# A change to a kernel

A Trainium2 kernel in raw Bass. Each change is traced through the code before it is run; then its result is given, and at the end why.

## The inputs

From the reference program:

~~~python
kernel_name = 'mk_macaron_d1_jaxref_r4_1f1334'
~~~

The reference program's inputs, by name, type and shape:

~~~text
L0_attn_x: float32 [8, 1024, 256]
L0_attn_Wa: float32 [256, 64]
L0_attn_ba: float32 [64]
L0_attn_Wb: float32 [256, 64]
L0_attn_bb: float32 [64]
L0_attn_Wc: float32 [256, 64]
L0_attn_bc: float32 [64]
L0_attn_Wd: float32 [256, 256]
L0_attn_bd: float32 [256]
L0_attn_Wy: float32 [64, 256]
L0_attn_by: float32 [256]
L0_ffn_ln_gamma: float32 [256]
L0_ffn_ln_beta: float32 [256]
L0_ffn_fc1_q: int32 [256, 1024]
L0_ffn_fc1_scales: float32 [2, 1024]
L0_ffn_fc1_bias: float32 [1024]
L0_ffn_fc2_q: int32 [1024, 256]
L0_ffn_fc2_scales: float32 [8, 256]
L0_ffn_fc2_bias: float32 [256]
~~~

## The kernel

This version passes the check below. Parts that the changes do not touch are left out, as marked.

~~~python
from contextlib import ExitStack
import concourse.bass as bass
from concourse import mybir
ALU = mybir.AluOpType
ACT = mybir.ActivationFunctionType
AX = mybir.AxisListType
F32 = mybir.dt.float32
F32R = mybir.dt.float32r
I32 = mybir.dt.int32
P = 128
TILE = 512
SUB = TILE // P
LAG = 4
WIDE = 4096.0
EPS = 1e-5
ZERO_POINT = 128.0
def macaron_kernel(nc, x, wa, ba, wb, bb, wc, bc, wd, bd, wy, by, gamma, beta,
                   q1, s1, b1, q2, s2, b2, out):
    B, S, D = x.shape
    N = wa.shape[1]
    F = q1.shape[1]
    NT = B * S // TILE
    KC = D // P
    FC = F // P
    PAIRS = (NT - 6) // 2
    NATIVE = 2
    SPLIT = FC - NATIVE
    SUMS = SPLIT + 1
    BANKS = (((1, 1, 2, 1, 0, 2, 1, 0), (0, 0, 0, 2, 1, 0, 2, 1)),
             ((2, 2, 1, 2, 0, 1, 2, 0), (0, 0, 0, 1, 2, 0, 1, 2)))
    STATISTICS_AT = (4, 5)
    RESIDUAL_AT = 1
    RSQRT_AT = 2
    NORMALISE_AT = ((6, 7), (5, 6), (5, 6))
    TURN_AT = ((4, 5), (1, 3), (0, 2))
    TURN_OUT_AT = ((((0, 0), 5), ((0, 1), 5), ((1, 0), 6), ((1, 1), 6)),
                   (((0, 0), 2), ((0, 1), 3), ((1, 0), 4), ((1, 1), 4)),
                   (((0, 0), 1), ((0, 1), 2), ((1, 0), 2), ((1, 1), 3)))
    LOWER_PART_AT = ((6, 7), (4, 5), (3, 4))
    WARM_UP = (20, 10)
    TURN_BACK_AT = (5, 6)
    ADD_AT = (5, 6)
    assert KC == 2 and 2 * N == P and S == 2 * TILE and FC == 8 and NT % 2 == 0
    assert s1.shape[0] == KC and s2.shape[0] == FC
    x_view = x.rearrange("b s d -> (b s) d").rearrange("(t a p) d -> p t a d", p=P, a=SUB)
    out_view = out.rearrange("b s d -> (b s) d").rearrange("(t a p) d -> p t a d", p=P, a=SUB)
    R_S1, R_B1 = 0, KC * FC
    R_S2 = R_B1 + FC
    R_B2 = R_S2 + FC * KC
    R_GAMMA = R_B2 + KC
    R_BETA = R_GAMMA + KC
    R_AB = R_BETA + KC
    R_C = R_AB + 1
    ROWS = R_C + 1
    with ExitStack() as ctx:
        def sb(name, shape, dt=F32):
            return ctx.enter_context(nc.sbuf_tensor(name, shape, dt))
        def sem(name):
            return ctx.enter_context(nc.semaphore(name))
# ... lines 60 to 62 left out
        q1_sb = sb("q1_sb", [P, KC, F], F32R)
# ... lines 64 to 66 left out
        w2_full = sb("w2_full", [P, NATIVE, D])
# ... lines 68 to 71 left out
        wc_parts = sb("wc_parts", [P, KC, 2, N], F32R)
        wy_hi = sb("wy_hi", [P, D], F32R)
        wy_lo = sb("wy_lo", [P, D], F32R)
        bias_parts = sb("bias_parts", [P, 2, D], F32R)
        ones = sb("ones", [P, P], F32R)
        rows = sb("rows", [ROWS, P])
        cols = sb("cols", [P, ROWS])
        ident = sb("ident", [P, P])
# ... lines 80 to 100 left out
        s2_wide = z_acc[:, 0, :, :].rearrange("p k n -> p (k n)")[:, 0:NATIVE * D].rearrange(
            "p (g d) -> p g d", g=NATIVE)
# ... lines 103 to 111 left out
        bias_raw = sb("bias_raw", [P, 2, D])
        wy_raw = sb("wy_raw", [P, D])
        wc_raw = sb("wc_raw", [P, KC, N])
        ps_fc1 = ctx.enter_context(nc.psum_tensor("ps_fc1", [P, 2, KC, TILE], F32))
        ps_z = ctx.enter_context(nc.psum_tensor("ps_z", [P, 3, TILE], F32))
        ps_tr = ctx.enter_context(nc.psum_tensor("ps_tr", [P, TILE], F32))
# ... lines 118 to 120 left out
        ps_c = ps_z[:, 1, :]
        ps_mix = ps_fc1
        x_loaded = [sem("x_loaded_even"), sem("x_loaded_odd")]
        x_half_loaded = sem("x_half_loaded")
        rows_zero = sem("rows_zero")
        rows_loaded = sem("rows_loaded")
        mixer_rows_loaded = sem("mixer_rows_loaded")
        q1_loaded = [sem(f"q1_loaded{k}") for k in range(KC)]
        q2_loaded = [sem(f"q2_loaded{k}") for k in range(KC)]
        mixer_loaded = sem("mixer_loaded")
        ident_zero = sem("ident_zero")
        consts_ready = sem("consts_ready")
        rows_turned = sem("rows_turned")
        cols_ready = sem("cols_ready")
        q1_ready = sem("q1_ready")
        q2_ready = sem("q2_ready")
        s2_loaded = sem("s2_loaded")
        w2_int_ready = sem("w2_int_ready")
        w2_ready = sem("w2_ready")
# ... lines 140 to 145 left out
        mixer_rounded = sem("mixer_rounded")
        mixer_ready = sem("mixer_ready")
# ... lines 148 to 153 left out
        xhat_ready = sem("xhat_ready")
# ... lines 155 to 184 left out
        def col(r):
            return cols[:, r:r + 1]
        def wait(eng, signal, count):
            if type(count) is not int or count > 0:
                eng.wait_ge(signal, count)
        def native(g):
            return g < NATIVE
        def added_after(g):
            return max(g - NATIVE + 2, 1)
        def split_count(ff, g):
            return SPLIT * ff + (g - NATIVE)
        def split_slot(g, par):
            return (g - NATIVE + SPLIT * par) % 4
        def slot_free(step, g):
            return 2 * step - (6 if g - 4 >= NATIVE else 2 * (FC - SPLIT) + 6)
        def bank_of(g, n, par):
            return ps_z[:, BANKS[par][n][g], :]
        def filled_before(bank, g, n, ff, par):
            here = [(j, m) for j in range(FC) for m in range(KC)]
            before = here[:here.index((g, n))] if g < FC else here
            for back, uses, p in ((0, before, par), (1, here, 1 - par)):
                for j, m in reversed(uses):
                    if BANKS[p][m][j] == bank:
                        return m, SUMS * (ff - back) + added_after(j)
        def mix_bank(t, par, half):
            if type(t) is int and t == NT - 1:
                return ps_z[:, half, :]
            return ps_mix[:, par, half, :]
        halves = (range(0, SUB // 2), range(SUB // 2, SUB))
        q2_halves = (slice(0, FC // 2), slice(FC // 2, FC))
        def over_tiles(eng, tile):
            tile(0, 0, 0, 3)
            tile(1, 1, 1, 3)
            with eng.Fori(0, PAIRS) as i:
                tile(2 * i + 2, 0, 2, 3)
                tile(2 * i + 3, 1, 2, 3)
            for behind in (3, 2, 1, 0):
                tile(NT - 1 - behind, 1 - behind % 2, 2, behind)
        def each_tile(tile):
            for t in range(NT):
                tile(t, t % 2, min(t, 2), min(NT - 1 - t, 3))
        block = ctx.enter_context(nc.Block())
        @block.sync
        def _(sp):
            sp.dma_start(resid[:, 0, 0:2, :], x_view[:, 0, 0:2, :]).then_inc(x_half_loaded, 16)
            sp.dma_start(resid[:, 0, 2:4, :], x_view[:, 0, 2:4, :]).then_inc(x_loaded[0], 16)
            for k in range(KC):
                sp.dma_start(q1_int[:, k, :], q1[k * P:(k + 1) * P, :]).then_inc(q1_loaded[k], 16)
            q2_view = q2.rearrange("(g p) d -> p g d", p=P)
            for k, part in enumerate(q2_halves):
                sp.dma_start(q2_int[:, part, :], q2_view[:, part, :]).then_inc(q2_loaded[k], 16)
            sp.dma_start(s2_wide, s2[0:NATIVE, :].rearrange("(o g) d -> o g d", o=1).broadcast_to(
                [P, NATIVE, D])).then_inc(s2_loaded, 16)
            sp.dma_start(resid[:, 1, :, :], x_view[:, 1, :, :]).then_inc(x_loaded[1], 16)
            for par in range(2):
                sp.wait_ge(x_loaded[par], 16)
                sp.dma_start(resid[:, 2 + par, :, :], x_view[:, 2 + par, :, :]).then_inc(x_loaded[par], 16)
            for dst, src in ((wab_sb[:, :, 0:N], wa), (wab_sb[:, :, N:2 * N], wb), (wc_raw[:, :, :], wc),
                             (wd_sb[:, :, :], wd)):
                sp.dma_start(dst, src.rearrange("(k p) n -> p k n", p=P)).then_inc(mixer_loaded, 16)
            sp.wait_ge(raw_zero, 1)
            for at in (0, N):
                sp.dma_start(wy_raw[at:at + N, :], wy).then_inc(mixer_loaded, 16)
            for at in (0, 32):
                for i, v in enumerate((by, bd)):
                    bias = v.rearrange("(a b n) -> a b n", a=1, b=1).broadcast_to([1, 2, D])
                    sp.dma_start(bias_raw[at + i:at + i + 1, :, :], bias).then_inc(mixer_loaded, 16)
            with sp.Fori(0, NT // 2 - 2) as i:
                for par in range(2):
                    sp.wait_ge(x_loaded[par], 16 * i + 32)
                    sp.dma_start(resid[:, 2 * i + (4 + par), :, :],
                                 x_view[:, 2 * i + (4 + par), :, :]).then_inc(x_loaded[par], 16)
            with sp.Fori(0, NT - 1) as t:
                sp.wait_ge(ffn_added, 2 * t + (2 * NT + 2))
                sp.dma_start(out_view[:, t, :, :], resid[:, t, :, :]).then_inc(stored, 16)
            for half in range(2):
                blocks = slice(2 * half, 2 * half + 2)
                sp.wait_ge(ffn_added, 4 * NT - 1 + half)
                sp.dma_start(out_view[:, NT - 1, blocks, :], resid[:, NT - 1, blocks, :]).then_inc(stored, 16)
            sp.wait_ge(stored, 16 * NT + 16)
        @block.gpsimd
        def _(pool):
            nc.gpsimd.memset(rows[:, :], 0.0).then_inc(rows_zero, 1)
            nc.gpsimd.memset(ident[:, :], 0.0).then_inc(ident_zero, 1)
            pool.wait_ge(ident_zero, 1)
            nc.gpsimd.affine_select(out=ident[:, :], in_=ident[:, :], compare_op=ALU.not_equal, fill=1.0,
                                    base=0, pattern=[[-1, P]], channel_multiplier=1).then_inc(consts_ready, 1)
            pool.wait_ge(consts_ready, 1)
            nc.gpsimd.memset(minus_half[:, :, :], -0.5).then_inc(consts_ready, 1)
            pool.wait_ge(consts_ready, 2)
            nc.gpsimd.memset(bias_raw[:, :, :], 0.0).then_inc(raw_zero, 1)
            for v, r, at in ((ba, R_AB, 0), (bb, R_AB, N), (bc, R_C, N)):
                pool.dma_start(rows[r:r + 1, at:at + N],
                               v.rearrange("(a n) -> a n", a=1)).then_inc(mixer_rows_loaded, 16)
            def rsqrt(ln, twice):
                pool.wait_ge(aggr_done, ln + 1)
                wait(pool, xhat_ready, ln)
                n = 2 if twice else 1
                if twice:
                    nc.gpsimd.tensor_scalar(var_terms[:, 0, :], mean_var[:, :, 1], 1.0 + EPS, EPS * EPS,
                                            ALU.mult, ALU.add)
                    nc.gpsimd.tensor_scalar(var_terms[:, 1, :], mean_var[:, :, 1], 4.0, 4.0 * EPS,
                                            ALU.mult, ALU.add)
                else:
                    nc.gpsimd.tensor_scalar(var_terms[:, 0, :], mean_var[:, :, 1], 1.0, EPS, ALU.mult, ALU.add)
                nc.gpsimd.tensor_scalar(neg_mean[:, :], mean_var[:, :, 0], -1.0, 0.0, ALU.mult,
                                        ALU.add).then_inc(terms_ready, 1)
                pool.wait_ge(terms_ready, ln + 1)
                nc.gpsimd.tensor_tensor(rstd[:, 0:n, :], var_terms[:, 0:n, :], minus_half[:, 0:n, :],
                                        ALU.pow).then_inc(rstd_ready, 1)
                pool.wait_ge(rstd_ready, ln + 1)
                if twice:
                    nc.gpsimd.tensor_scalar(res_scale[:, :], rstd[:, 1, :], 1.0, 1.0, ALU.mult, ALU.add)
                means = neg_mean[:, :].rearrange("p (o a) -> p o a", o=1).broadcast_to([P, n, SUB])
                nc.gpsimd.tensor_tensor(shift[:, 0:n, :], rstd[:, 0:n, :], means, ALU.mult).then_inc(shift_ready, 1)
            def normalise(ln, t, blocks=range(SUB)):
                if blocks[0] == 0:
                    pool.wait_ge(shift_ready, ln + 1)
                    wait(pool, turned, 2 * ln)
                for a in blocks:
                    last = nc.gpsimd.tensor_scalar(xhat[:, a, :], resid[:, t, a, :], rstd[:, 0, a:a + 1],
                                                   shift[:, 0, a:a + 1], ALU.mult, ALU.add)
                if blocks[-1] == SUB - 1 or ln == 0:
                    last.then_inc(xhat_ready, 1)
            def residual(ln, t, blocks=range(SUB)):
                if blocks[0] == 0:
                    pool.wait_ge(xhat_ready, ln + 1)
                    if ln == 0:
                        pool.wait_ge(xhat_half_ready, 1)
                for a in blocks:
                    last = nc.gpsimd.tensor_scalar(resid[:, t, a, :], resid[:, t, a, :], res_scale[:, a:a + 1],
                                                   shift[:, 1, a:a + 1], ALU.mult, ALU.add)
                if blocks[-1] == SUB - 1:
                    last.then_inc(resid_scaled, 1)
            def h_low(ln, ff, par, c):
                pool.wait_ge(h_hi_ready, 2 * ff + (c + 1))
                wait(pool, fc1_done, FC * ff - FC)
                nc.gpsimd.tensor_tensor(h_lo[:, par, c, :], h_full[:, c, :], h_hi[:, par, c, :].bitcast(F32),
                                        ALU.subtract).then_inc(h_ready, 1)
            def g_low(ff, g, par):
                if native(g):
                    return
                step, slot = FC * ff + g, split_slot(g, par)
                pool.wait_ge(g_hi_ready, step + 1)
                wait(pool, fc2_done, slot_free(step, g))
                nc.gpsimd.tensor_tensor(g_lo[:, slot, :], g_full[:, g % 2, :], g_hi[:, slot, :].bitcast(F32),
                                        ALU.subtract).then_inc(g_ready, 1)
            def xn_low(t, par, c):
                pool.wait_ge(turned_out, 2 * t + (2 * NT + c + 1))
                nc.gpsimd.tensor_tensor(xn_lo[:, par, c, :], xn[:, par, c, :], xn_hi[:, par, c, :].bitcast(F32),
                                        ALU.subtract).then_inc(xn_ready, 1)
            def cs_low(t, par):
                pool.wait_ge(cs_hi_ready, t + 1)
                if t == NT - 2:
                    pool.wait_ge(resid_scaled, NT + 1)
                elif t == NT - 1:
                    pool.wait_ge(h_ready, 2 * NT + 2)
                else:
                    pool.wait_ge(xn_ready, 2 * t + 4)
                nc.gpsimd.tensor_tensor(cs_parts[N:2 * N, par, :], cs_full, cs_parts[0:N, par, :].bitcast(F32),
                                        ALU.subtract).then_inc(cs_lo_ready, 1)
                pool.wait_ge(cs_lo_ready, t + 1)
            def feed_forward(ff0, ln0):
                def tile(t, par, before, behind):
                    ff, ln = t + ff0, t + ln0
                    lower_at, normalise_at = LOWER_PART_AT[before], NORMALISE_AT[before]
                    for f in range(FC):
                        if f >= 1:
                            g_low(ff, f - 1, par)
                        elif before:
                            g_low(ff - 1, FC - 1, 1 - par)
                        else:
                            rsqrt(ln0 + 1, True)
                            normalise(ln0 + 1, 1)
                        if f in lower_at:
                            if behind >= 1:
                                h_low(ln + 1, ff + 1, 1 - par, lower_at.index(f))
                            elif ff0 == 0:
                                xn_low(0, 0, lower_at.index(f))
                        if behind >= 2 or ff0 == 0:
                            t2, twice = (t + 2, True) if behind >= 2 else (1 - behind, False)
                            if f == RSQRT_AT:
                                rsqrt(ln + 2, twice)
                            if f in normalise_at:
                                normalise(ln + 2, t2, halves[normalise_at.index(f)])
                        if behind >= 1 and f == RESIDUAL_AT:
                            residual(ln + 1, t + 1)
                if ff0 == 0:
                    rsqrt(ln0, True)
                    normalise(ln0, 0, halves[0])
                    residual(ln0, 0)
                    for c in range(KC):
                        h_low(ln0, ff0, 0, c)
                    pool.wait_ge(s2_loaded, 16)
                    pool.wait_ge(w2_int_ready, 1)
                    nc.gpsimd.tensor_tensor(w2_full[:, :, :], w2_full[:, :, :], s2_wide,
                                            ALU.mult).then_inc(w2_ready, 1)
                each_tile(tile)
                g_low(ff0 + NT - 1, FC - 1, 1)
            feed_forward(0, 0)
            def mixer_tile(t, par, before, behind):
                if before:
                    cs_low(t - 1, 1 - par)
# ... lines 388 to 400 left out
        def _(act):
# ... lines 402 to 404 left out
                     (s2.rearrange("g (n p) -> (g n) p", p=P), R_S2, FC * KC),
                     (b2.rearrange("(n p) -> n p", p=P), R_B2, KC),
                     (gamma.rearrange("(k p) -> k p", p=P), R_GAMMA, KC),
                     (beta.rearrange("(k p) -> k p", p=P), R_BETA, KC)]
            for src, r, n in small:
                act.dma_start(rows[r:r + n, :], src).then_inc(rows_loaded, 16)
            act.wait_ge(consts_ready, 2)
            nc.scalar.activation(silu_table[:, :], minus_half[:, 0, 0:1], ACT.Silu)
            act.wait_ge(rows_turned, 1)
            nc.scalar.activation(cols[:, :], ps_tr2[:, 0:ROWS], ACT.Copy).then_inc(cols_ready, 1)
            for k in range(KC):
                act.wait_ge(q1_loaded[k], 16)
                nc.scalar.activation(q1_sb[:, k, :], q1_int[:, k, :], ACT.Copy,
                                     bias=-ZERO_POINT).then_inc(q1_ready, 1)
            act.wait_ge(cols_ready, 1)
            def affine(ln, ff, par, c, outs=(0, 1), bank=ps_tr):
                if 0 in outs:
                    act.wait_ge(turned, 2 * ln + (c + 1))
                    wait(act, h_ready, 2 * ff + (c - 1))
                    nc.scalar.activation(h_full[:, c, :], bank[:, :], ACT.Identity, bias=col(R_BETA + c),
                                         scale=col(R_GAMMA + c)).then_inc(turned_out, 1)
                if 1 in outs:
                    act.wait_ge(turned_out, 2 * ln + (c + 1))
                    wait(act, fc1_done, FC * ff - FC)
                    nc.scalar.activation(h_hi[:, par, c, :], h_full[:, c, :], ACT.Copy).then_inc(h_hi_ready, 1)
            def normalise(ln, t, blocks, signal):
                act.wait_ge(shift_ready, ln + 1)
                wait(act, turned, 2 * ln)
                for a in blocks:
                    last = nc.scalar.activation(xhat[:, a, :], resid[:, t, a, :], ACT.Identity,
                                                bias=shift[:, 0, a:a + 1], scale=rstd[:, 0, a:a + 1])
                last.then_inc(signal, 1)
            def first_group(step, f):
                act.wait_ge(fc1_done, step + 1)
                wait(act, y_ready, step - 1)
                nc.scalar.activation(u_sb[:, f % 2, :], ps_fc1[:, f % 2, 0, :], ACT.Identity,
                                     bias=col(R_B1 + f), scale=col(R_S1 + f)).then_inc(u_ready, 1)
            def first_sum(ff, par):
                for n in range(KC):
                    act.wait_ge(fc2_done, 2 * (FC * ff + (NATIVE - 1)) + (n + 1))
                    wait(act, back_done, 2 * ff - 2)
                    nc.scalar.activation(z_acc[:, par, n, :], bank_of(NATIVE - 1, n, par), ACT.Identity,
                                         bias=col(R_B2 + n)).then_inc(z_added[n], 1)
# ... lines 448 to 459 left out
            def turn_out(t, par, c, outs=(0, 1), bank=ps_tr):
                if 0 in outs:
                    act.wait_ge(turned, 2 * t + (2 * NT + c + 1))
                    nc.scalar.activation(xn[:, par, c, :], bank[:, :], ACT.Copy)
                if 1 in outs:
                    if type(t) is int and t < 2:
                        act.wait_ge(fc1_done, FC * (NT - 1 + t))
                    nc.scalar.activation(xn_hi[:, par, c, :], bank[:, :], ACT.Copy).then_inc(turned_out, 1)
            def feed_forward(ff0, ln0):
                def tile(t, par, before, behind):
                    ff, ln = t + ff0, t + ln0
                    for f in range(FC):
                        first_group(FC * ff + f, f)
                        if f >= 1:
                            silu(ff, f - 1, par)
                        elif before:
                            silu(ff - 1, FC - 1, 1 - par)
                        for (c, rounded), at in TURN_OUT_AT[before]:
                            if at != f:
                                continue
                            if behind:
                                affine(ln + 1, ff + 1, 1 - par, c, (rounded,))
                            elif ff0 == 0:
                                turn_out(0, 0, c, (rounded,))
                        if f - LAG == NATIVE - 1:
                            first_sum(ff, par)
                if ff0 == 0:
                    normalise(ln0, 0, halves[1], xhat_half_ready)
                    for c in range(KC):
                        affine(ln0, ff0, 0, c, bank=(ps_tr, ps_tr2)[c])
                    for k in range(KC):
                        act.wait_ge(q2_loaded[k], 16)
                    nc.scalar.activation(w2_full[:, :, :], q2_int[:, 0:NATIVE, :], ACT.Copy,
                                         bias=-ZERO_POINT).then_inc(w2_int_ready, 1)
                    nc.scalar.activation(q2_sb[:, :, :], q2_int[:, NATIVE:FC, :], ACT.Copy,
                                         bias=-ZERO_POINT).then_inc(q2_ready, 1)
                over_tiles(act, tile)
                silu(ff0 + NT - 1, FC - 1, 1)
            feed_forward(0, 0)
            def mixer_tile(t, par, before, behind):
                act.wait_ge(ab_done, t + 1)
                nc.scalar.activation(a_sb[:, par, :], ps_ab[0:N, :], ACT.Sigmoid,
                                     bias=cols[0:N, R_AB:R_AB + 1]).then_inc(a_ready, 1)
                nc.scalar.activation(b_sb[:, par, :], ps_ab[N:2 * N, :], ACT.Identity,
                                     bias=cols[N:2 * N, R_AB:R_AB + 1]).then_inc(b_ready, 1)
                act.wait_ge(c_done, t + 1)
                nc.scalar.activation(c_part, ps_c[N:2 * N, :], ACT.Identity,
                                     bias=cols[N:2 * N, R_C:R_C + 1]).then_inc(c_part_ready, 1)
                for c in range(KC) if before else ():
                    if behind:
# ... lines 510 to 519 left out
                wait(act, mix_done, 2 * t - 2)
                nc.scalar.activation(cs_parts[0:N, par, :], cs_full, ACT.Copy).then_inc(cs_hi_ready, 1)
            for c in range(KC):
                turn_out(1, 1, c)
# ... lines 524 to 526 left out
        def _(dve):
            def statistics(t, blocks=range(SUB)):
                for a in blocks:
                    last = nc.vector.bn_stats(stats[:, a, :], resid[:, t, a, :])
                if blocks[-1] == SUB - 1:
                    last.then_inc(stats_done, 1)
            def variance(ln):
                dve.wait_ge(stats_done, ln + 1)
                wait(dve, terms_ready, ln)
                nc.vector.memset(wait_holder[:, :], 0.0)
                for a in range(SUB):
                    last = nc.vector.bn_aggr(mean_var[:, a, :], stats[:, a, :])
                last.then_inc(aggr_done, 1)
            def second_group(step, f):
                dve.wait_ge(u_ready, step + 1)
                wait(dve, g_hi_ready, step - 3)
                nc.vector.scalar_tensor_tensor(out=y_sb[:, f % 4, :], in0=ps_fc1[:, f % 2, 1, :],
                                               scalar=col(R_S1 + FC + f), in1=u_sb[:, f % 2, :],
                                               op0=ALU.mult, op1=ALU.add).then_inc(y_ready, 1)
            def add_group(ff, g, par, parts=range(KC)):
                for n in parts if not native(g) else ():
                    dve.wait_ge(fc2_done, 2 * (FC * ff + g) + (n + 1))
                    dve.wait_ge(z_added[n], SUMS * ff + (added_after(g) - 1))
                    z = z_acc[:, par, n, :]
                    nc.vector.scalar_tensor_tensor(out=z, in0=bank_of(g, n, par), scalar=col(R_S2 + KC * g + n),
                                                   in1=z, op0=ALU.mult, op1=ALU.add).then_inc(z_added[n], 1)
            def add_ffn(ff, t, half, bank=back_banks[0]):
                dve.wait_ge(back_done, 2 * ff + (half + 1))
                dve.wait_ge(resid_scaled, ff + 1)
                part = resid[:, t, 2 * half:2 * half + 2, :]
                nc.vector.scalar_tensor_tensor(out=part, in0=bank.rearrange("p (a d) -> p a d", a=2),
                                               scalar=0.25, in1=part, op0=ALU.mult,
                                               op1=ALU.add).then_inc(ffn_added, 1)
            def feed_forward(ff0, ln0):
                def tile(t, par, before, behind):
                    ff, ln = t + ff0, t + ln0
                    for f in range(FC):
                        here = f >= LAG
                        group = (ff if here else ff - 1, (f - LAG) % FC, par if here else 1 - par)
                        if before or here:
                            add_group(*group, range(1))
                        second_group(FC * ff + f, f)
                        if before or here:
                            add_group(*group, range(1, KC))
                        if ff0 and not before and f == 1:
                            for half in range(2):
                                add_mixer(NT - 1, 1, half)
                        if ff0 == 0 and f == STATISTICS_AT[0]:
                            prepare_mixer(behind)
                        if not before and f == 3:
                            if ff0 == 0:
                                dve.wait_ge(x_loaded[0], 32)
                            statistics(2)
                            variance(ln0 + 2)
                        if (behind >= 3 or ff0 == 0) and f in STATISTICS_AT:
                            if behind >= 3 and ff0 == 0 and f == STATISTICS_AT[0]:
                                dve.wait_ge(x_loaded[1 - par], 8 * t + (32 if par == 0 else 40))
                            if not before and f == STATISTICS_AT[0]:
                                dve.wait_ge(aggr_done, ln0 + 3)
                            statistics(t + 3 if behind >= 3 else 2 - behind, halves[STATISTICS_AT.index(f)])
                            if f == STATISTICS_AT[1]:
                                variance(ln + 3)
                        if before and f in ADD_AT:
                            add_ffn(ff - 1, t - 1, ADD_AT.index(f))
                if ff0 == 0:
                    dve.wait_ge(consts_ready, 1)
                    nc.vector.tensor_scalar(ones[:, :], ident[:, :], 0.0, 1.0, ALU.mult, ALU.add)
                    dve.wait_ge(x_half_loaded, 16)
                    statistics(0, halves[0])
                    dve.wait_ge(x_loaded[0], 16)
                    statistics(0, halves[1])
                    variance(ln0)
                    for k in range(KC):
                        largest_of(k, q1_int[:, k, :], q1_loaded[k])
                    for k, part in enumerate(q2_halves):
                        largest_of(KC + k, q2_int[:, part, :].rearrange("p g d -> p (g d)"), q2_loaded[k])
                    find_width()
                    dve.wait_ge(x_loaded[1], 16)
                    statistics(1)
                    variance(ln0 + 1)
                over_tiles(dve, tile)
                end = ff0 + NT
                for f in range(LAG):
                    add_group(end - 1, FC + f - LAG, 1)
                for half in range(2):
                    add_ffn(end - 1, NT - 1, half, back_banks[half if ff0 else 0])
            def prepare_mixer(behind):
                if behind == 3:
                    return
                if behind == 2:
                    dve.wait_ge(mixer_loaded, 16 * 10)
                    nc.vector.tensor_copy(wc_parts[:, :, 0, :], wc_raw[:, :, :])
                    nc.vector.tensor_copy(wy_hi[:, :], wy_raw[:, :])
                    nc.vector.tensor_copy(bias_parts[:, :, :], bias_raw[:, :, :]).then_inc(mixer_rounded, 1)
                    return
                dve.wait_ge(mixer_rounded, 1)
                if behind == 1:
                    nc.vector.tensor_tensor(wc_parts[:, :, 1, :], wc_raw[:, :, :],
                                            wc_parts[:, :, 0, :].bitcast(F32), ALU.subtract)
                    nc.vector.tensor_tensor(wy_lo[:, :], wy_raw[:, :], wy_hi[:, :].bitcast(F32), ALU.subtract)
                    return
                nc.vector.tensor_tensor(bias_parts[32:34, :, :], bias_raw[32:34, :, :],
                                        bias_parts[32:34, :, :].bitcast(F32),
                                        ALU.subtract).then_inc(mixer_ready, 1)
            def add_mixer(t, par, half):
                dve.wait_ge(mix_done, 2 * t + (half + 1))
                part = resid[:, t, 2 * half:2 * half + 2, :]
                nc.vector.tensor_tensor(part, mix_bank(t, par, half).rearrange("p (a d) -> p a d", a=2), part,
                                        ALU.add).then_inc(mix_added, 1)
            def largest_of(i, q, loaded):
                dve.wait_ge(loaded, 16)
                nc.vector.tensor_reduce(out=largest[:, i:i + 1], in_=q, axis=AX.X, op=ALU.max,
                                        apply_absolute_value=True).then_inc(largest_found, 1)
            def find_width():
                dve.wait_ge(largest_found, 4)
# ... lines 642 to 651 left out
                with dve.If(wide > 0):
                    dve.wait_ge(q1_ready, KC)
                    dve.wait_ge(q2_ready, 1)
                    dve.wait_ge(w2_int_ready, 1)
                    chunks = [(q1_low[:, k, :], q1_sb[:, k, :], q1_int[:, k, :]) for k in range(KC)]
                    chunks += [(q2_low[:, :, :], q2_sb[:, :, :], q2_int[:, NATIVE:FC, :])]
                    for i, (low, high, whole) in enumerate(chunks):
# ... lines 659 to 661 left out
                        nc.vector.tensor_tensor(low, whole.bitcast(F32), high.bitcast(F32),
                                                ALU.subtract).then_inc(wide_ready, 1)
            feed_forward(0, 0)
            def scan(t, par):
                dve.wait_ge(b_ready, t + 1)
                nc.vector.scalar_tensor_tensor(out=drive[:, par, :], in0=a_sb[:, par, :], scalar=1.0,
                                               in1=b_sb[:, par, :], op0=ALU.subtract,
                                               op1=ALU.mult).then_inc(drive_ready, 1)
                dve.wait_ge(drive_ready, t + 1)
                nc.vector.tensor_tensor_scan(state[:, par, :], a_sb[:, par, :], drive[:, par, :],
                                             state[:, 0, TILE - 1:TILE] if par else 0.0,
                                             ALU.mult, ALU.subtract).then_inc(state_ready, 1)
            def mixer_tile(t, par, before, behind):
                twice = behind < 2
# ... lines 676 to 681 left out
                dve.wait_ge(c_part_ready, t + 1)
                nc.vector.tensor_tensor(c_sum, ps_c[0:N, :], c_part, ALU.add).then_inc(c_sum_ready, 1)
                if not before:
                    scan(t, par)
# ... lines 686 to 690 left out
                wait(dve, cs_lo_ready, t)
                nc.vector.tensor_tensor(cs_full, c_sb[:, par, :], state[:, par, :], ALU.mult).then_inc(cs_ready, 1)
            over_tiles(dve, mixer_tile)
            feed_forward(NT, 2 * NT)
        @block.tensor
        def _(pe):
            pe.wait_ge(consts_ready, 1)
            pe.wait_ge(rows_loaded, 16 * 6)
            pe.wait_ge(mixer_rows_loaded, 16 * 3)
            nc.tensor.transpose(ps_tr2[:, 0:ROWS], rows[:, :], ident[0:ROWS, 0:ROWS]).then_inc(rows_turned, 1)
            def turn(ln, c, bank=ps_tr, banks=1):
                pe.wait_ge(xhat_ready, ln + 1)
                wait(pe, turned_out, 2 * ln + (c - banks + 1))
                for a in range(SUB):
                    last = nc.tensor.transpose(bank[:, a * P:(a + 1) * P], xhat[:, a, c * P:(c + 1) * P],
                                               ident[:, :])
                last.then_inc(turned, 1)
            def products(out, pairs, start=True, stop=True):
                for i, (w, v) in enumerate(pairs):
                    last = nc.tensor.matmul(out, w, v, start=start and i == 0, stop=stop and i == len(pairs) - 1)
                return last
            def fc1(step, ff, f, par):
                if f == 0:
                    pe.wait_ge(h_ready, 2 * ff + 2)
                wait(pe, y_ready, step - 1)
                for k in range(KC):
                    last = products(ps_fc1[:, f % 2, k, :],
                                    [(w[:, k, f * P:(f + 1) * P], h[:, par, k, :])
                                     for w in q1_parts for h in (h_hi, h_lo)])
                last.then_inc(fc1_done, 1)
            def fc2(ff, g, par):
                if native(g):
                    if type(ff) is int and ff == 0 and g == 0:
                        pe.wait_ge(w2_ready, 1)
                    pe.wait_ge(g_hi_ready, FC * ff + (g + 1))
                else:
                    pe.wait_ge(g_ready, split_count(ff, g) + 1)
                for n in range(KC):
                    if g == 0 or not native(g):
                        chunk, count = filled_before(BANKS[par][n][g], g, n, ff, par)
                        wait(pe, z_added[chunk], count)
                    at = slice(n * P, (n + 1) * P)
                    if native(g):
                        last = nc.tensor.matmul(bank_of(g, n, par), w2_full[:, g, at], g_native[:, g, :],
                                                start=g == 0, stop=g == NATIVE - 1)
                    else:
                        last = products(bank_of(g, n, par), [(w[:, g - NATIVE, at], v[:, split_slot(g, par), :])
                                                             for w in q2_parts for v in (g_hi, g_lo)])
                    last.then_inc(fc2_done, 1)
            def turn_back(ff, par, half, turns, bank=back_banks[0]):
                for n in range(KC):
                    pe.wait_ge(z_added[n], SUMS * ff + SUMS)
                pe.wait_ge(turned_out, turns)
                wait(pe, ffn_added, 2 * ff + (half if bank is back_banks[0] else 0))
                for a in range(2):
                    at = (2 * half + a) * P
# ... lines 747 to 750 left out
            def feed_forward(ff0, ln0):
                def tile(t, par, before, behind):
                    ff, ln = t + ff0, t + ln0
                    for f in range(FC):
                        fc1(FC * ff + f, ff, f, par)
                        if ff0 and not before and f == LAG:
                            pe.wait_ge(mix_added, 2 * NT)
                        if f >= LAG:
                            fc2(ff, f - LAG, par)
                        elif before:
                            fc2(ff - 1, FC + f - LAG, 1 - par)
                        if (behind or ff0 == 0) and f in TURN_AT[before]:
                            if f == TURN_AT[before][0]:
                                wait(pe, ffn_added, 2 * ff - 2)
                            turn(ln + 1, TURN_AT[before].index(f))
                        if ff0 and not before and f == 1:
                            y_products(NT - 1, 1)
                        if before and f in TURN_BACK_AT:
                            turn_back(ff - 1, 1 - par, TURN_BACK_AT.index(f),
                                      2 * ln + (4 if behind or ff0 == 0 else 2))
                over_tiles(pe, tile)
                end = ff0 + NT
                for f in range(LAG):
                    fc2(end - 1, FC + f - LAG, 1)
                    if ff0 == 0 and f < 2:
                        if f == 0:
                            pe.wait_ge(mixer_ready, 1)
                            pe.wait_ge(turned_out, 2 * NT + 2)
                            pe.wait_ge(y_ready, FC * NT - 1)
                        d_products(0, 0, f)
                        if f == 0:
                            pe.wait_ge(ffn_added, 2 * NT - 2)
                        turn(NT + 1, f)
                if ff0:
                    for half in range(2):
                        turn_back(end - 1, 1, half, 6 * NT, back_banks[half])
            def d_products(t, par, half):
                nc.tensor.matmul(mix_bank(t, par, half), ones[:, :],
                                 bias_parts[:, :, :].rearrange("p b d -> p (b d)"), start=True, stop=False,
                                 skip_group_check=True)
                for a in range(2):
                    at = (2 * half + a) * P
                    for k in range(KC):
                        nc.tensor.matmul(mix_bank(t, par, half)[:, a * D:(a + 1) * D], xn[:, par, k, at:at + P],
                                         wd_sb[:, k, :], start=False, stop=False, skip_group_check=True)
            def y_products(t, par):
                pe.wait_ge(cs_lo_ready, t + 1)
                for a in range(SUB):
                    for w in (wy_hi, wy_lo):
                        mm = nc.tensor.matmul(mix_bank(t, par, a // 2)[:, (a % 2) * D:(a % 2 + 1) * D],
                                              cs_parts[:, par, a * P:(a + 1) * P], w[:, :], start=False,
                                              stop=a % 2 == 1 and w is wy_lo, skip_group_check=True)
                    if a % 2:
                        mm.then_inc(mix_done, 1)
            def wait_bank(bank):
                chunk, count = filled_before(bank, FC, 0, NT - 1, 1)
                pe.wait_ge(z_added[chunk], count)
            def mixer_tile(t, par, before, behind):
                pe.wait_ge(turned_out, 2 * t + (2 * NT + 2))
# ... lines 810 to 838 left out
                    y_products(t - 1, 1 - par)
            def program():
                feed_forward(0, 0)
                over_tiles(pe, mixer_tile)
                pe.wait_ge(mix_added, 2 * NT - 2)
                feed_forward(NT, 2 * NT)
            def warm_up(count):
                for _ in range(count):
                    nc.tensor.matmul(ps_fc1[:, 0, 0, 0:P], ident[:, :], ident[:, :], start=True, stop=True)
            warm_up(WARM_UP[0])
            pe.wait_ge(cols_ready, 1)
            pe.wait_ge(xhat_half_ready, 1)
            for c in range(KC):
                turn(0, c, (ps_tr, ps_tr2)[c], 2)
            warm_up(WARM_UP[1])
            pe.wait_ge(largest_found, 5)
            nc.tensor.transpose(ps_z[0:1, 0, 0:P], largest[:, 4:5], ident[:, :]).then_inc(largest_turned, 1)
            pe.wait_ge(flag_ready, 1)
            wide = pe.value_load(wide_flag[0:1, 0:1], min_val=0, max_val=1)
            with pe.If(wide < 1):
                q1_parts, q2_parts = (q1_sb,), (q2_sb,)
# ... lines 860 to 864 left out
_INS = ['L0_attn_x', 'L0_attn_Wa', 'L0_attn_ba', 'L0_attn_Wb', 'L0_attn_bb', 'L0_attn_Wc', 'L0_attn_bc',
# ... lines 866 to 868 left out
def kernel(**inputs):
# ... lines 870 to 875 left out
    for name in _INS:
        a = _np.ascontiguousarray(inputs[name])
        arrays[f"in_{name}"] = a
        args.append(nc.dram_tensor(f"in_{name}", a.shape, _mybir.dt.from_np(a.dtype), kind="ExternalInput").ap())
    shape = inputs['L0_attn_x'].shape
    out = nc.dram_tensor("out_x", shape, _mybir.dt.float32, kind="ExternalOutput").ap()
# ... lines 882 to 885 left out
~~~

## The check

Each version is built for the chip and then run in the instruction-level simulator with its race detector on. The run must end, and the outputs must be finite and agree with the reference within bounds. A version can fail by a data race, a semaphore race, a deadlock, NaN or inf, wrong values, a read of memory that it has not written, or a refusal by the build. The simulator fills memory that was never written with NaN and refuses most reads of bytes that still belong to an earlier tile. The race detector takes semaphore waits and drains, with what follows from them, as order. Queue order serves between TensorE's matmuls and transposes, except in the row-tile case below; on another engine it does not order a compute instruction's write after an earlier compute instruction's read, whatever the distance. It also counts as data races, when nothing orders them, two engines on one PSUM bank and 32-partition quadrant, reads included; two matmuls from different row tiles of one tiling mode into one bank and quadrant; and two Pool instructions in which different Q7 cores both read or both write the same 16 partitions, the cores being counted from each operand's start partition. A wait on an engine's compute instruction covers its earlier compute instructions. Most reads of SBUF or PSUM bytes last written under another tensor's name are refused, padding included.

## Change 1, to the kernel above

~~~diff
--- before.py
+++ after.py
@@ -30,14 +30,14 @@
              ((2, 2, 1, 2, 0, 1, 2, 0), (0, 0, 0, 1, 2, 0, 1, 2)))
     STATISTICS_AT = (4, 5)
     RESIDUAL_AT = 1
-    RSQRT_AT = 2
-    NORMALISE_AT = ((6, 7), (5, 6), (5, 6))
-    TURN_AT = ((4, 5), (1, 3), (0, 2))
+    RSQRT_AT = (5, 3, 2)
+    NORMALISE_AT = ((6, 7), (6, 7), (5, 6))
+    TURN_AT = ((4, 5), (2, 4), (0, 2))
     TURN_OUT_AT = ((((0, 0), 5), ((0, 1), 5), ((1, 0), 6), ((1, 1), 6)),
-                   (((0, 0), 2), ((0, 1), 3), ((1, 0), 4), ((1, 1), 4)),
+                   (((0, 0), 3), ((0, 1), 4), ((1, 0), 5), ((1, 1), 5)),
                    (((0, 0), 1), ((0, 1), 2), ((1, 0), 2), ((1, 1), 3)))
-    LOWER_PART_AT = ((6, 7), (4, 5), (3, 4))
-    WARM_UP = (20, 10)
+    LOWER_PART_AT = ((4, 4), (5, 6), (3, 4))
+    WARM_UP = 14
     TURN_BACK_AT = (5, 6)
     ADD_AT = (5, 6)
     assert KC == 2 and 2 * N == P and S == 2 * TILE and FC == 8 and NT % 2 == 0
@@ -124,7 +124,6 @@
         x_half_loaded = sem("x_half_loaded")
         rows_zero = sem("rows_zero")
         rows_loaded = sem("rows_loaded")
-        mixer_rows_loaded = sem("mixer_rows_loaded")
         q1_loaded = [sem(f"q1_loaded{k}") for k in range(KC)]
         q2_loaded = [sem(f"q2_loaded{k}") for k in range(KC)]
         mixer_loaded = sem("mixer_loaded")
@@ -273,9 +272,6 @@
             nc.gpsimd.memset(minus_half[:, :, :], -0.5).then_inc(consts_ready, 1)
             pool.wait_ge(consts_ready, 2)
             nc.gpsimd.memset(bias_raw[:, :, :], 0.0).then_inc(raw_zero, 1)
-            for v, r, at in ((ba, R_AB, 0), (bb, R_AB, N), (bc, R_C, N)):
-                pool.dma_start(rows[r:r + 1, at:at + N],
-                               v.rearrange("(a n) -> a n", a=1)).then_inc(mixer_rows_loaded, 16)
             def rsqrt(ln, twice):
                 pool.wait_ge(aggr_done, ln + 1)
                 wait(pool, xhat_ready, ln)
@@ -329,6 +325,12 @@
                 wait(pool, fc2_done, slot_free(step, g))
                 nc.gpsimd.tensor_tensor(g_lo[:, slot, :], g_full[:, g % 2, :], g_hi[:, slot, :].bitcast(F32),
                                         ALU.subtract).then_inc(g_ready, 1)
+            def prepare_mixer():
+                pool.wait_ge(mixer_rounded, 1)
+                nc.gpsimd.tensor_tensor(wc_parts[:, :, 1, :], wc_raw[:, :, :],
+                                        wc_parts[:, :, 0, :].bitcast(F32), ALU.subtract).then_inc(mixer_ready, 1)
+                nc.gpsimd.tensor_tensor(wy_lo[:, :], wy_raw[:, :], wy_hi[:, :].bitcast(F32),
+                                        ALU.subtract).then_inc(mixer_ready, 1)
             def xn_low(t, par, c):
                 pool.wait_ge(turned_out, 2 * t + (2 * NT + c + 1))
                 nc.gpsimd.tensor_tensor(xn_lo[:, par, c, :], xn[:, par, c, :], xn_hi[:, par, c, :].bitcast(F32),
@@ -355,30 +357,27 @@
                             g_low(ff - 1, FC - 1, 1 - par)
                         else:
                             rsqrt(ln0 + 1, True)
-                            normalise(ln0 + 1, 1)
-                        if f in lower_at:
-                            if behind >= 1:
-                                h_low(ln + 1, ff + 1, 1 - par, lower_at.index(f))
-                            elif ff0 == 0:
-                                xn_low(0, 0, lower_at.index(f))
+                        for c in range(KC):
+                            if f == lower_at[c] and behind >= 1:
+                                h_low(ln + 1, ff + 1, 1 - par, c)
+                            elif f == lower_at[c] and ff0 == 0:
+                                xn_low(0, 0, c)
                         if behind >= 2 or ff0 == 0:
                             t2, twice = (t + 2, True) if behind >= 2 else (1 - behind, False)
-                            if f == RSQRT_AT:
+                            if f == RSQRT_AT[before]:
                                 rsqrt(ln + 2, twice)
                             if f in normalise_at:
                                 normalise(ln + 2, t2, halves[normalise_at.index(f)])
                         if behind >= 1 and f == RESIDUAL_AT:
                             residual(ln + 1, t + 1)
+                        if ff0 == 0 and behind == 1 and f == 7:
+                            prepare_mixer()
                 if ff0 == 0:
                     rsqrt(ln0, True)
                     normalise(ln0, 0, halves[0])
                     residual(ln0, 0)
                     for c in range(KC):
                         h_low(ln0, ff0, 0, c)
-                    pool.wait_ge(s2_loaded, 16)
-                    pool.wait_ge(w2_int_ready, 1)
-                    nc.gpsimd.tensor_tensor(w2_full[:, :, :], w2_full[:, :, :], s2_wide,
-                                            ALU.mult).then_inc(w2_ready, 1)
                 each_tile(tile)
                 g_low(ff0 + NT - 1, FC - 1, 1)
             feed_forward(0, 0)
@@ -408,15 +407,17 @@
                      (beta.rearrange("(k p) -> k p", p=P), R_BETA, KC)]
             for src, r, n in small:
                 act.dma_start(rows[r:r + n, :], src).then_inc(rows_loaded, 16)
+            for v, r, at in ((ba, R_AB, 0), (bb, R_AB, N), (bc, R_C, N)):
+                act.dma_start(rows[r:r + 1, at:at + N], v.rearrange("(a n) -> a n", a=1)).then_inc(rows_loaded, 16)
             act.wait_ge(consts_ready, 2)
             nc.scalar.activation(silu_table[:, :], minus_half[:, 0, 0:1], ACT.Silu)
             act.wait_ge(rows_turned, 1)
             nc.scalar.activation(cols[:, :], ps_tr2[:, 0:ROWS], ACT.Copy).then_inc(cols_ready, 1)
-            for k in range(KC):
+            act.wait_ge(cols_ready, 1)
+            def convert_q1(k):
                 act.wait_ge(q1_loaded[k], 16)
                 nc.scalar.activation(q1_sb[:, k, :], q1_int[:, k, :], ACT.Copy,
                                      bias=-ZERO_POINT).then_inc(q1_ready, 1)
-            act.wait_ge(cols_ready, 1)
             def affine(ln, ff, par, c, outs=(0, 1), bank=ps_tr):
                 if 0 in outs:
                     act.wait_ge(turned, 2 * ln + (c + 1))
@@ -434,6 +435,11 @@
                     last = nc.scalar.activation(xhat[:, a, :], resid[:, t, a, :], ACT.Identity,
                                                 bias=shift[:, 0, a:a + 1], scale=rstd[:, 0, a:a + 1])
                 last.then_inc(signal, 1)
+            def round_mixer():
+                act.wait_ge(mixer_loaded, 16 * 10)
+                nc.scalar.activation(wc_parts[:, :, 0, :], wc_raw[:, :, :], ACT.Copy)
+                nc.scalar.activation(wy_hi[:, :], wy_raw[:, :], ACT.Copy)
+                nc.scalar.activation(bias_parts[:, :, :], bias_raw[:, :, :], ACT.Copy).then_inc(mixer_rounded, 1)
             def first_group(step, f):
                 act.wait_ge(fc1_done, step + 1)
                 wait(act, y_ready, step - 1)
@@ -483,10 +489,16 @@
                                 turn_out(0, 0, c, (rounded,))
                         if f - LAG == NATIVE - 1:
                             first_sum(ff, par)
+                        if not before and f == 1:
+                            normalise(ln0 + 1, 1, range(SUB), xhat_ready)
+                        if ff0 == 0 and behind == 2 and f == 7:
+                            round_mixer()
                 if ff0 == 0:
                     normalise(ln0, 0, halves[1], xhat_half_ready)
+                    convert_q1(0)
                     for c in range(KC):
                         affine(ln0, ff0, 0, c, bank=(ps_tr, ps_tr2)[c])
+                    convert_q1(1)
                     for k in range(KC):
                         act.wait_ge(q2_loaded[k], 16)
                     nc.scalar.activation(w2_full[:, :, :], q2_int[:, 0:NATIVE, :], ACT.Copy,
@@ -571,8 +583,8 @@
                         if ff0 and not before and f == 1:
                             for half in range(2):
                                 add_mixer(NT - 1, 1, half)
-                        if ff0 == 0 and f == STATISTICS_AT[0]:
-                            prepare_mixer(behind)
+                        if ff0 == 0 and not behind and f == STATISTICS_AT[0]:
+                            lower_bias()
                         if not before and f == 3:
                             if ff0 == 0:
                                 dve.wait_ge(x_loaded[0], 32)
@@ -604,27 +616,18 @@
                     dve.wait_ge(x_loaded[1], 16)
                     statistics(1)
                     variance(ln0 + 1)
+                    dve.wait_ge(s2_loaded, 16)
+                    dve.wait_ge(w2_int_ready, 1)
+                    nc.vector.tensor_tensor(w2_full[:, :, :], w2_full[:, :, :], s2_wide,
+                                            ALU.mult).then_inc(w2_ready, 1)
                 over_tiles(dve, tile)
                 end = ff0 + NT
                 for f in range(LAG):
                     add_group(end - 1, FC + f - LAG, 1)
                 for half in range(2):
                     add_ffn(end - 1, NT - 1, half, back_banks[half if ff0 else 0])
-            def prepare_mixer(behind):
-                if behind == 3:
-                    return
-                if behind == 2:
-                    dve.wait_ge(mixer_loaded, 16 * 10)
-                    nc.vector.tensor_copy(wc_parts[:, :, 0, :], wc_raw[:, :, :])
-                    nc.vector.tensor_copy(wy_hi[:, :], wy_raw[:, :])
-                    nc.vector.tensor_copy(bias_parts[:, :, :], bias_raw[:, :, :]).then_inc(mixer_rounded, 1)
-                    return
+            def lower_bias():
                 dve.wait_ge(mixer_rounded, 1)
-                if behind == 1:
-                    nc.vector.tensor_tensor(wc_parts[:, :, 1, :], wc_raw[:, :, :],
-                                            wc_parts[:, :, 0, :].bitcast(F32), ALU.subtract)
-                    nc.vector.tensor_tensor(wy_lo[:, :], wy_raw[:, :], wy_hi[:, :].bitcast(F32), ALU.subtract)
-                    return
                 nc.vector.tensor_tensor(bias_parts[32:34, :, :], bias_raw[32:34, :, :],
                                         bias_parts[32:34, :, :].bitcast(F32),
                                         ALU.subtract).then_inc(mixer_ready, 1)
@@ -694,9 +697,12 @@
             feed_forward(NT, 2 * NT)
         @block.tensor
         def _(pe):
+            def warm_up():
+                for _ in range(WARM_UP):
+                    nc.tensor.matmul(ps_fc1[:, 0, 0, 0:P], ident[:, :], ident[:, :], start=True, stop=True)
             pe.wait_ge(consts_ready, 1)
-            pe.wait_ge(rows_loaded, 16 * 6)
-            pe.wait_ge(mixer_rows_loaded, 16 * 3)
+            warm_up()
+            pe.wait_ge(rows_loaded, 16 * 9)
             nc.tensor.transpose(ps_tr2[:, 0:ROWS], rows[:, :], ident[0:ROWS, 0:ROWS]).then_inc(rows_turned, 1)
             def turn(ln, c, bank=ps_tr, banks=1):
                 pe.wait_ge(xhat_ready, ln + 1)
@@ -714,6 +720,8 @@
                     pe.wait_ge(h_ready, 2 * ff + 2)
                 wait(pe, y_ready, step - 1)
                 for k in range(KC):
+                    if type(ff) is int and ff == 0 and f == 0:
+                        pe.wait_ge(q1_ready, k + 1)
                     last = products(ps_fc1[:, f % 2, k, :],
                                     [(w[:, k, f * P:(f + 1) * P], h[:, par, k, :])
                                      for w in q1_parts for h in (h_hi, h_lo)])
@@ -724,6 +732,8 @@
                         pe.wait_ge(w2_ready, 1)
                     pe.wait_ge(g_hi_ready, FC * ff + (g + 1))
                 else:
+                    if type(ff) is int and ff == 0 and g == NATIVE:
+                        pe.wait_ge(q2_ready, 1)
                     pe.wait_ge(g_ready, split_count(ff, g) + 1)
                 for n in range(KC):
                     if g == 0 or not native(g):
@@ -774,7 +784,7 @@
                     fc2(end - 1, FC + f - LAG, 1)
                     if ff0 == 0 and f < 2:
                         if f == 0:
-                            pe.wait_ge(mixer_ready, 1)
+                            pe.wait_ge(mixer_ready, 3)
                             pe.wait_ge(turned_out, 2 * NT + 2)
                             pe.wait_ge(y_ready, FC * NT - 1)
                         d_products(0, 0, f)
@@ -842,15 +852,10 @@
                 over_tiles(pe, mixer_tile)
                 pe.wait_ge(mix_added, 2 * NT - 2)
                 feed_forward(NT, 2 * NT)
-            def warm_up(count):
-                for _ in range(count):
-                    nc.tensor.matmul(ps_fc1[:, 0, 0, 0:P], ident[:, :], ident[:, :], start=True, stop=True)
-            warm_up(WARM_UP[0])
             pe.wait_ge(cols_ready, 1)
             pe.wait_ge(xhat_half_ready, 1)
             for c in range(KC):
                 turn(0, c, (ps_tr, ps_tr2)[c], 2)
-            warm_up(WARM_UP[1])
             pe.wait_ge(largest_found, 5)
             nc.tensor.transpose(ps_z[0:1, 0, 0:P], largest[:, 4:5], ident[:, :]).then_inc(largest_turned, 1)
             pe.wait_ge(flag_ready, 1)
~~~

### Trace

1. Hunks in order.
 - Schedule constants: `RSQRT_AT` becomes a tuple indexed by `before`; the `before` 0 and 1 rows of `NORMALISE_AT`, `TURN_AT`, `TURN_OUT_AT` and `LOWER_PART_AT` move; `WARM_UP` becomes 14.
 - `mixer_rows_loaded` goes. Three row DMAs move from Pool to ACT and count on `rows_loaded`.
 - Pool gains `prepare_mixer` (wc_parts[..1..], wy_lo, two `mixer_ready`). It loses `normalise(ln0 + 1, 1)` and the `w2_full` multiply. `RSQRT_AT[before]` is used.
 - ACT: `convert_q1` is split around `affine`; `round_mixer` is added; `normalise(ln0 + 1, 1, range(SUB), xhat_ready)` runs at f == 1.
 - DVE: `lower_bias` replaces `prepare_mixer`; the `w2_full` multiply arrives.
 - PE: one early warm-up; `rows_loaded` 16*9; new q1_ready and q2_ready waits; `mixer_ready` 3.

2. Rows. The `small` list takes six DMAs (s1, b1, s2, b2, gamma, beta), and three more on the same semaphore make 9. PE waits `16 * 9`, the full total, so partial counts from DMAs in flight cannot satisfy it. The wait of ACT for `rows_zero` lies in left-out lines 402-404, but the six older DMAs write the same memset tensor after it. No other use of `mixer_rows_loaded` is printed.

3. Warm-up. It reads `ident` after `consts_ready` 1, which `affine_select` posts, and writes ps_fc1 before any other engine reads that bank. The next writer is PE itself. Removing the later warm-ups takes away no wait.

4. Does PE read q1_sb or q2_sb too early? `convert_q1(1)` now follows the first `affine`, so h_ready no longer implies q1_sb[:,1]. `fc1` waits `q1_ready, k + 1` when `ff == 0 and f == 0`, and tile(0,0,0,3) gives a Python integer ff. Later steps are behind it on PE. For q2, g == NATIVE waits `q2_ready` 1. Could `affine` overwrite q1_int first? Its declaration is left out, but the wide branch on DVE already reads q1_int after `q2_ready`, which ACT posts after both affines. The bytes had to survive them already.

5. Start-up cycle? ACT affine needs `turned`, and PE issues turn(0, c) before waiting for `largest_found`. DVE's wide branch needs q1_ready 2, q2_ready and w2_int_ready, all from ACT after the affines. ACT needs nothing from DVE there beyond variance(0). The chain ends.

6. w2_full on DVE. It waits s2_loaded and w2_int_ready, and both SBUF inputs start at partition 0. s2_wide is a view of z_acc; `first_sum` overwrites z_acc after fc2_done, and fc2(0) waits w2_ready, so the DVE read comes first. No fault.

7. Normalise of tile 1 on ACT.
 - RAW: ACT waits shift_ready ln0+2, which follows rsqrt(ln0+1), aggr_done, and the statistics that read resid[:,1] after its load.
 - xhat WAR: `wait(act, turned, 2 * ln)` with ln = 1 is 2, both turns of tile 0; in the second phase it is 4NT+... = 2(2NT+1), both turns of ln0.
 - resid WAR: Pool `residual(ln + 1, t + 1)` at f = 1 waits xhat_ready ln0+2, which ACT posts after its last read.
 - shift and rstd WAR: rsqrt(ln0+2) waits the same count.
 - Semaphore: xhat_ready is now raised by Pool and ACT. ACT's raise to 2 follows shift_ready 2, and that rsqrt waited xhat_ready 1. Pool's raise to 3 follows rsqrt(2), which waited 2. The increments are in one order.
 - Pool no longer waits shift_ready ln0+2 at tile 0; residual's xhat_ready wait, through ACT, covers shift and the earlier res_scale.

8. Does tile 0 deadlock with LOWER (4,4)? Pool at f = 4 does g_low(3), then blocks until h_hi_ready from ACT f = 6.
 - PE f = 4: fc1(4), fc2(0), turn c 0, whose xhat comes from ACT f = 1. ACT f = 5 copies c 0 out; PE f = 5 turn c 1 then has its turned_out.
 - DVE f = 5 issues second_group(5) (y_ready 6), then `variance(ln0+3)` waits terms_ready ln0+3 from Pool's rsqrt at f = 5, behind the blocked h_low.
 - ACT f = 6: first_group(6) needs fc1_done 7 and y_ready 5; fc1(6) needs y_ready 5. Both are met. silu(5) is partly left out; its data y_sb for step 5 is already written, and its g_full slot 1 was last read by g_low(3), which Pool did before blocking.
 - ACT `first_sum` at f = 5 needs fc2(1), which PE issues at f = 5. Affine c 1 needs turned from PE f = 5 and h_ready of the previous tile.
 So ACT posts h_hi_ready, Pool goes on to rsqrt at f = 5 (aggr_done from DVE f = 3), and DVE is released. The second phase adds `add_mixer` at DVE f = 1, whose mix_done needs y_products at PE f = 1 and no later Pool step in this tile; the source of its cs_lo_ready is partly in left-out lines.

9. Tile 0's tail and tile 1. Pool normalise(ln0+2) at f = 6 waits turned 2(ln0+2), met by PE f = 5. Tile 1 PE turn c 0 at f = 2 needs Pool f = 7 of tile 0, whose g_low(6) needs ACT f = 7. PE's fc2(4) and fc2(5) need g_low(4) and g_low(5), done sooner. ACT copies c 0 at f = 3, PE turns c 1 at f = 4, ACT copies it at f = 5. PE turn_back at f = 5 waits turned_out 2*ln+4; ACT reaches that affine after first_group(5) and silu(4), and fc1(5) is already issued. g_low(2) at Pool f = 3 precedes rsqrt, so g_full slot 0 is free for silu(4). DVE f = 5 variance waits that rsqrt at f = 3. No cycle.
 h_low at f = 5 and 6 follows ACT f = 4 and 5. The h_hi slot is guarded by `fc1_done, FC * ff - FC`. Later tiles keep (0,2), (5,6) and RSQRT 2.

10. Stats reuse on DVE: a later bn_stats write follows an earlier bn_aggr read. y_ready of second_group(6) comes after the variance at f = 5; PE fc1(8) waits it, ACT and then DVE's u_ready follow. The read is ordered.

11. Mixer weights. ACT `round_mixer` runs once, at tile NT-3 f = 7, after mixer_loaded 160: 4 + 2 + 4 = 10 DMAs. mixer_rounded on its last activation covers the two earlier ones. Pool at tile NT-2 f = 7 waits mixer_rounded and posts twice; DVE at the last tile f = 4 waits it and posts once. The PE wait is 3, the exact total, so the order of increments does not matter. `bias_parts[32:34]` is rewritten by DVE after ACT's write. All operands of Pool's `prepare_mixer` start at partition 0, so each core keeps its own partitions, and all are SBUF. ACT writing F32R by Copy is the form used for q1_sb.

12. Pool loses its bias-row DMAs, but `raw_zero` still follows `consts_ready` 2. `lower_at[c]` and `RSQRT_AT[before]` index tuples with `before` 0 to 2. Nothing printed still uses the removed names.

13. No fault is found. The riskiest change is `LOWER_PART_AT[0] = (4, 4)` with rsqrt at 5, since Pool then holds DVE at f = 5; it closes because `wait(act, y_ready, step - 1)` asks only 5 at step 6. The riskiest new access is ACT's xhat write, closed by `wait(act, turned, 2 * ln)`. What remains is in the left-out silu and mixer lines. The forecast is a pass.

Verdict before the run: it passes the check (chance of passing: 82 in 100).

### Result

The version passed the check.

## Why change 1 passed

A near version failed with a data race:

~~~text
RaceCondition: Single-core race (core 0)
READ(q1_sb) without proper synchronization with prior op WRITE(q1_sb) which is Activation instruction #19, but this READ is only synchronized with Activation instructions through #18.
Prior Instruction I-1871 : ACT Activation wait:S[q1_loaded1]>=16 out=[dt.float32r@q1_sb_set+1024:[[2048, 128], [1, 1024]]] in=[dt.int32@q1_int_set+1024:[[2048, 128], [1, 1024]], -128, 1, 0] func=ActivationFunctionType.Copy  update:S[q1_ready]++1
[cut]
~~~

From that version to this one (the hunks that bear on the fault; 5 others are left out):

~~~diff
--- before.py
+++ after.py
@@ -719,4 +721,6 @@
                 wait(pe, y_ready, step - 1)
                 for k in range(KC):
+                    if type(ff) is int and ff == 0 and f == 0:
+                        pe.wait_ge(q1_ready, k + 1)
                     last = products(ps_fc1[:, f % 2, k, :],
                                     [(w[:, k, f * P:(f + 1) * P], h[:, par, k, :])
~~~

The near version broke at `q1_sb`. Before the change, ACT converted both chunks ahead of the two `affine` calls. PE's `h_ready` wait passed through Pool's `h_low` and ACT's `h_hi` copies, and so covered the conversions as earlier ACT work. Now `convert_q1(1)` follows both affines, so `h_ready` reaches only the last `h_hi` copy.

`pe.wait_ge(q1_ready, k + 1)` restores the order. `fc1` takes it at `ff == 0 and f == 0` before each k, and the first `tile(0, 0, 0, 3)` gives an integer `ff`. For k = 1 it asks 2, which only `convert_q1(1)` supplies. Later `fc1` steps come behind that wait on PE.

The near version lacks that line. Its message names the write I-1871, the Copy into the second chunk that waits on `q1_loaded1` and is ACT #19, while the read is ordered only through #18. That fits #18 being the last `h_hi` copy. The reading instruction is cut off; it is likely the first k = 1 matmul of `fc1`.

The deciding rule is the check's: a wait on an engine's compute instruction covers its earlier compute instructions, not a later one. The message shows it applied.

On a chip. No chip run of this version is shown, and a pass in the simulator leaves that open.

The trace in hindsight. The forecast was right. Step 4 decided it: it asked whether `h_ready` still implies the second chunk of `q1_sb`, saw that it does not, and closed it with the new wait; the near run confirms that danger. One detail of step 1 is false: it says that the `before` 0 and 1 rows of four tables move, but in `NORMALISE_AT`, `TURN_AT` and `TURN_OUT_AT` only the `before` 1 row moves, and row 0 changes in `LOWER_PART_AT` alone. Steps 8 and 9 use the right values, so nothing rests on the slip. Recounted: nine row DMAs, ten mixer loads, three `mixer_ready` increments, and y_ready 5 asked at step 6 with 6 already posted. Step 13 ranked the (4, 4) schedule above this access, though the near run failed on the access. Steps 8 and 9 rested partly on the left-out silu, turn_back and mixer lines; the pass settles the deadlock and xhat doubts for the simulator only.

To carry over. When a weight conversion moves behind the instruction whose semaphore used to cover it, check that the consumer's waits still reach the conversion, by its own count or by that of a later compute instruction of the same engine, before its first read.
